# Fewer semaphore increments on the tensor engine: coarser hand-offs for the transform, reduction and hot look-up stages, and shifted one-hot building

A Trainium2 kernel in raw Bass, reviewed for correctness before it was run.

## The reference

~~~python
import numpy as np
import jax
import jax.numpy as jnp
def _softmax(x, axis=-1):
    return jax.nn.softmax(x, axis=axis)
def _gelu(x):
    return jax.nn.gelu(x, approximate=True)
def _silu(x):
    return jax.nn.silu(x)
def _sigmoid(x):
    return jax.nn.sigmoid(x)
def _layernorm(x, axis=-1, eps=1e-05):
    m = jnp.mean(x, axis=axis, keepdims=True)
    v = jnp.var(x, axis=axis, keepdims=True)
    return (x - m) / jnp.sqrt(v + eps)
def _scatter_add(tgt, idx, src, axis=0):
    return tgt.at[idx].add(src)
def _segment_sum(src, seg, n):
    return jax.ops.segment_sum(src, seg, n)
kernel_name = 'mk_dlrm_tower_d1_rec_r8_0105bd'
def setup_inputs(seed: int=0):
    np.random.seed(seed)
    _w = jnp.asarray
    def _rec_inputs():
        import jax
        import jax.numpy as jnp
        _tk = jax.random.key(seed)
        dense_ctx = jax.random.normal(jax.random.fold_in(_tk, 190), (2048, 16), jnp.float32)
        ids = jnp.stack([jax.random.randint(jax.random.fold_in(_tk, 200 + f), (2048,), 0, v, jnp.int32) for f, v in enumerate([1000, 1250, 1000, 12500, 1000, 125000, 12500, 1000, 1000, 12500, 12500, 1000, 125000, 1000, 125000, 1250, 125000, 1250, 1000, 1250, 1000, 125000, 125000, 1000, 12500, 125000, 1000, 12500, 1250, 12500, 1250, 1000, 1000, 1000, 1000, 1250, 1000, 1250, 1000, 1250])], axis=1)
        tbl_0 = 0.05 * jax.random.normal(jax.random.fold_in(_tk, 500 + 0), (1000, 32), jnp.float32)
        tbl_1 = 0.05 * jax.random.normal(jax.random.fold_in(_tk, 500 + 1), (1250, 32), jnp.float32)
        tbl_2 = 0.05 * jax.random.normal(jax.random.fold_in(_tk, 500 + 2), (1000, 32), jnp.float32)
        tbl_3 = 0.05 * jax.random.normal(jax.random.fold_in(_tk, 500 + 3), (12500, 32), jnp.float32)
        tbl_4 = 0.05 * jax.random.normal(jax.random.fold_in(_tk, 500 + 4), (1000, 32), jnp.float32)
        tbl_5 = 0.05 * jax.random.normal(jax.random.fold_in(_tk, 500 + 5), (125000, 32), jnp.float32)
        tbl_6 = 0.05 * jax.random.normal(jax.random.fold_in(_tk, 500 + 6), (12500, 32), jnp.float32)
        tbl_7 = 0.05 * jax.random.normal(jax.random.fold_in(_tk, 500 + 7), (1000, 32), jnp.float32)
        tbl_8 = 0.05 * jax.random.normal(jax.random.fold_in(_tk, 500 + 8), (1000, 32), jnp.float32)
        tbl_9 = 0.05 * jax.random.normal(jax.random.fold_in(_tk, 500 + 9), (12500, 32), jnp.float32)
        tbl_10 = 0.05 * jax.random.normal(jax.random.fold_in(_tk, 500 + 10), (12500, 32), jnp.float32)
        tbl_11 = 0.05 * jax.random.normal(jax.random.fold_in(_tk, 500 + 11), (1000, 32), jnp.float32)
        tbl_12 = 0.05 * jax.random.normal(jax.random.fold_in(_tk, 500 + 12), (125000, 32), jnp.float32)
        tbl_13 = 0.05 * jax.random.normal(jax.random.fold_in(_tk, 500 + 13), (1000, 32), jnp.float32)
        tbl_14 = 0.05 * jax.random.normal(jax.random.fold_in(_tk, 500 + 14), (125000, 32), jnp.float32)
        tbl_15 = 0.05 * jax.random.normal(jax.random.fold_in(_tk, 500 + 15), (1250, 32), jnp.float32)
        tbl_16 = 0.05 * jax.random.normal(jax.random.fold_in(_tk, 500 + 16), (125000, 32), jnp.float32)
        tbl_17 = 0.05 * jax.random.normal(jax.random.fold_in(_tk, 500 + 17), (1250, 32), jnp.float32)
        tbl_18 = 0.05 * jax.random.normal(jax.random.fold_in(_tk, 500 + 18), (1000, 32), jnp.float32)
        tbl_19 = 0.05 * jax.random.normal(jax.random.fold_in(_tk, 500 + 19), (1250, 32), jnp.float32)
        tbl_20 = 0.05 * jax.random.normal(jax.random.fold_in(_tk, 500 + 20), (1000, 32), jnp.float32)
        tbl_21 = 0.05 * jax.random.normal(jax.random.fold_in(_tk, 500 + 21), (125000, 32), jnp.float32)
        tbl_22 = 0.05 * jax.random.normal(jax.random.fold_in(_tk, 500 + 22), (125000, 32), jnp.float32)
        tbl_23 = 0.05 * jax.random.normal(jax.random.fold_in(_tk, 500 + 23), (1000, 32), jnp.float32)
        tbl_24 = 0.05 * jax.random.normal(jax.random.fold_in(_tk, 500 + 24), (12500, 32), jnp.float32)
        tbl_25 = 0.05 * jax.random.normal(jax.random.fold_in(_tk, 500 + 25), (125000, 32), jnp.float32)
        tbl_26 = 0.05 * jax.random.normal(jax.random.fold_in(_tk, 500 + 26), (1000, 32), jnp.float32)
        tbl_27 = 0.05 * jax.random.normal(jax.random.fold_in(_tk, 500 + 27), (12500, 32), jnp.float32)
        tbl_28 = 0.05 * jax.random.normal(jax.random.fold_in(_tk, 500 + 28), (1250, 32), jnp.float32)
        tbl_29 = 0.05 * jax.random.normal(jax.random.fold_in(_tk, 500 + 29), (12500, 32), jnp.float32)
        tbl_30 = 0.05 * jax.random.normal(jax.random.fold_in(_tk, 500 + 30), (1250, 32), jnp.float32)
        tbl_31 = 0.05 * jax.random.normal(jax.random.fold_in(_tk, 500 + 31), (1000, 32), jnp.float32)
        tbl_32 = 0.05 * jax.random.normal(jax.random.fold_in(_tk, 500 + 32), (1000, 32), jnp.float32)
        tbl_33 = 0.05 * jax.random.normal(jax.random.fold_in(_tk, 500 + 33), (1000, 32), jnp.float32)
        tbl_34 = 0.05 * jax.random.normal(jax.random.fold_in(_tk, 500 + 34), (1000, 32), jnp.float32)
        tbl_35 = 0.05 * jax.random.normal(jax.random.fold_in(_tk, 500 + 35), (1250, 32), jnp.float32)
        tbl_36 = 0.05 * jax.random.normal(jax.random.fold_in(_tk, 500 + 36), (1000, 32), jnp.float32)
        tbl_37 = 0.05 * jax.random.normal(jax.random.fold_in(_tk, 500 + 37), (1250, 32), jnp.float32)
        tbl_38 = 0.05 * jax.random.normal(jax.random.fold_in(_tk, 500 + 38), (1000, 32), jnp.float32)
        tbl_39 = 0.05 * jax.random.normal(jax.random.fold_in(_tk, 500 + 39), (1250, 32), jnp.float32)
        _rk = jax.random.fold_in(_tk, 7)
        W_top1 = 0.0354441 * jax.random.normal(jax.random.fold_in(_tk, 801), (796, 512), jnp.float32)
        W_top2 = 0.0441942 * jax.random.normal(jax.random.fold_in(_tk, 802), (512, 256), jnp.float32)
        W_top3 = 0.0625 * jax.random.normal(jax.random.fold_in(_tk, 803), (256, 1), jnp.float32)
        b_top1 = jnp.zeros((512,), jnp.float32)
        b_top2 = jnp.zeros((256,), jnp.float32)
        return (dense_ctx, ids, tbl_0, tbl_1, tbl_2, tbl_3, tbl_4, tbl_5, tbl_6, tbl_7, tbl_8, tbl_9, tbl_10, tbl_11, tbl_12, tbl_13, tbl_14, tbl_15, tbl_16, tbl_17, tbl_18, tbl_19, tbl_20, tbl_21, tbl_22, tbl_23, tbl_24, tbl_25, tbl_26, tbl_27, tbl_28, tbl_29, tbl_30, tbl_31, tbl_32, tbl_33, tbl_34, tbl_35, tbl_36, tbl_37, tbl_38, tbl_39, W_top1, b_top1, W_top2, b_top2, W_top3)
    dense_ctx, ids, tbl_0, tbl_1, tbl_2, tbl_3, tbl_4, tbl_5, tbl_6, tbl_7, tbl_8, tbl_9, tbl_10, tbl_11, tbl_12, tbl_13, tbl_14, tbl_15, tbl_16, tbl_17, tbl_18, tbl_19, tbl_20, tbl_21, tbl_22, tbl_23, tbl_24, tbl_25, tbl_26, tbl_27, tbl_28, tbl_29, tbl_30, tbl_31, tbl_32, tbl_33, tbl_34, tbl_35, tbl_36, tbl_37, tbl_38, tbl_39, W_top1, b_top1, W_top2, b_top2, W_top3 = _rec_inputs()
    def _L0_rec_setup():
        import jax, jax.numpy as jnp
        import numpy as np
        NUM_FIELDS = 40
        _I_IDX, _J_IDX = np.triu_indices(NUM_FIELDS, k=1)
        key = jax.random.key(seed)
        k1, k2 = jax.random.split(key)
        batch, num_fields, embed_dim = (1024, NUM_FIELDS, 32)
        num_interactions = num_fields * (num_fields - 1) // 2
        embeddings = jax.random.normal(k1, (batch, num_fields, embed_dim), dtype=jnp.float32)
        W = jax.random.normal(k2, (num_interactions, embed_dim, embed_dim), dtype=jnp.float32)
        return {'embeddings': embeddings, 'W': W}
    _L0_rec_all = _L0_rec_setup()
    _L0_rec_in = {k: v for k, v in _L0_rec_all.items() if k in ('W',)}
    del _L0_rec_all
    return {'dense_ctx': dense_ctx, 'ids': ids, 'tbl_0': tbl_0, 'tbl_1': tbl_1, 'tbl_2': tbl_2, 'tbl_3': tbl_3, 'tbl_4': tbl_4, 'tbl_5': tbl_5, 'tbl_6': tbl_6, 'tbl_7': tbl_7, 'tbl_8': tbl_8, 'tbl_9': tbl_9, 'tbl_10': tbl_10, 'tbl_11': tbl_11, 'tbl_12': tbl_12, 'tbl_13': tbl_13, 'tbl_14': tbl_14, 'tbl_15': tbl_15, 'tbl_16': tbl_16, 'tbl_17': tbl_17, 'tbl_18': tbl_18, 'tbl_19': tbl_19, 'tbl_20': tbl_20, 'tbl_21': tbl_21, 'tbl_22': tbl_22, 'tbl_23': tbl_23, 'tbl_24': tbl_24, 'tbl_25': tbl_25, 'tbl_26': tbl_26, 'tbl_27': tbl_27, 'tbl_28': tbl_28, 'tbl_29': tbl_29, 'tbl_30': tbl_30, 'tbl_31': tbl_31, 'tbl_32': tbl_32, 'tbl_33': tbl_33, 'tbl_34': tbl_34, 'tbl_35': tbl_35, 'tbl_36': tbl_36, 'tbl_37': tbl_37, 'tbl_38': tbl_38, 'tbl_39': tbl_39, 'W_top1': W_top1, 'b_top1': b_top1, 'W_top2': W_top2, 'b_top2': b_top2, 'W_top3': W_top3, 'L0_rec_W': _L0_rec_in['W']}
def reference(dense_ctx, ids, tbl_0, tbl_1, tbl_2, tbl_3, tbl_4, tbl_5, tbl_6, tbl_7, tbl_8, tbl_9, tbl_10, tbl_11, tbl_12, tbl_13, tbl_14, tbl_15, tbl_16, tbl_17, tbl_18, tbl_19, tbl_20, tbl_21, tbl_22, tbl_23, tbl_24, tbl_25, tbl_26, tbl_27, tbl_28, tbl_29, tbl_30, tbl_31, tbl_32, tbl_33, tbl_34, tbl_35, tbl_36, tbl_37, tbl_38, tbl_39, W_top1, b_top1, W_top2, b_top2, W_top3, L0_rec_W):
    import jax
    import jax.numpy as jnp
    def _L0_rec_ref(embeddings, W):
        import jax, jax.numpy as jnp
        import numpy as np
        NUM_FIELDS = 40
        _I_IDX, _J_IDX = np.triu_indices(NUM_FIELDS, k=1)
        vi = embeddings[:, _I_IDX, :]
        vj = embeddings[:, _J_IDX, :]
        return jnp.einsum('bke,kef,bkf->bk', vi, W, vj)
    e = jnp.stack([tbl_0[ids[:, 0]], tbl_1[ids[:, 1]], tbl_2[ids[:, 2]], tbl_3[ids[:, 3]], tbl_4[ids[:, 4]], tbl_5[ids[:, 5]], tbl_6[ids[:, 6]], tbl_7[ids[:, 7]], tbl_8[ids[:, 8]], tbl_9[ids[:, 9]], tbl_10[ids[:, 10]], tbl_11[ids[:, 11]], tbl_12[ids[:, 12]], tbl_13[ids[:, 13]], tbl_14[ids[:, 14]], tbl_15[ids[:, 15]], tbl_16[ids[:, 16]], tbl_17[ids[:, 17]], tbl_18[ids[:, 18]], tbl_19[ids[:, 19]], tbl_20[ids[:, 20]], tbl_21[ids[:, 21]], tbl_22[ids[:, 22]], tbl_23[ids[:, 23]], tbl_24[ids[:, 24]], tbl_25[ids[:, 25]], tbl_26[ids[:, 26]], tbl_27[ids[:, 27]], tbl_28[ids[:, 28]], tbl_29[ids[:, 29]], tbl_30[ids[:, 30]], tbl_31[ids[:, 31]], tbl_32[ids[:, 32]], tbl_33[ids[:, 33]], tbl_34[ids[:, 34]], tbl_35[ids[:, 35]], tbl_36[ids[:, 36]], tbl_37[ids[:, 37]], tbl_38[ids[:, 38]], tbl_39[ids[:, 39]]], axis=1)
    z = _L0_rec_ref(e, L0_rec_W)
    z = z.reshape(z.shape[0], -1)
    h = jnp.concatenate([z, dense_ctx], axis=1)
    h = jnp.maximum(h @ W_top1 + b_top1, 0.0)
    h = jnp.maximum(h @ W_top2 + b_top2, 0.0)
    y = h @ W_top3
    return y
_drawn_inputs = setup_inputs
def setup_inputs(seed=0):
    import zlib
    import numpy as np
    out = dict(_drawn_inputs(seed))
    spreads = {'b_top1': (0.0, 0.1), 'b_top2': (0.0, 0.1)}
    factors = {}
    for name, (base, spread) in spreads.items():
        noise = np.random.default_rng([zlib.crc32(name.encode()), seed]).standard_normal(out[name].shape)
        drawn = base * np.exp(spread * noise) if base else spread * noise
        out[name] = jnp.asarray(drawn.astype(out[name].dtype))
    for name, factor in factors.items():
        out[name] = (out[name] * factor).astype(out[name].dtype)
    return out
~~~

## The kernel before

This version passed the check below.

~~~python
import math
from contextlib import ExitStack
import numpy as np
import concourse.bass as bass
from concourse import mybir
F32 = mybir.dt.float32
BF16 = mybir.dt.bfloat16
I32 = mybir.dt.int32
I16 = mybir.dt.int16
ACT = mybir.ActivationFunctionType
ALU = mybir.AluOpType
PART = 128
BATCH, FIELDS, EMB, DENSE = 2048, 40, 32, 16
HID1, HID2 = 512, 256
CHUNK = 512
CHUNKS = BATCH // CHUNK
Q = PART // EMB
GROUPS = FIELDS // Q
GATHERS = CHUNK // EMB
PAIRS = FIELDS * (FIELDS - 1) // 2
PER_KT = EMB // Q
DENSE_ROW = Q * (PER_KT - 1)
M1, M2 = HID1 // PART, HID2 // PART
MIXES = ((0, 1, 1, 1), (0, 0, 0, 1), (1, 1, 0, 0))
def plan_quads():
    quads = []
    for p in range(GROUPS // 2):
        c, g = 2 * p, 2 * p + 1
        mix = [("mix", p, k) for k in range(len(MIXES))]
        both = [[(0, g, ("group", c)), (1, g, mix[2]), (2, c, mix[1]), (3, c, mix[1])],
                [(0, c, ("group", g)), (1, c, mix[0]), (3, g, ("group", g)), (2, g, mix[2])]]
        of_c = [[(r, c, ("group", other)) for r in range(Q)] for other in range(c)]
        of_g = [[(r, g, ("group", other)) for r in range(Q)] for other in range(c)]
        quads += of_c + of_g[:2] + both + of_g[2:]
    return quads
def fields_of(tile):
    if tile[0] == "group":
        return [tile[1] * Q + q for q in range(Q)]
    return [(2 * tile[1] + side) * Q + q for q, side in enumerate(MIXES[tile[2]])]
def groups_in(tile):
    return {field // Q for field in fields_of(tile)}
QUAD = plan_quads()
QUADS = len(QUAD)
TOTAL = CHUNKS * QUADS
KT = -(-QUADS // PER_KT)
assert QUADS % PER_KT < PER_KT and {frozenset((g * Q + r, f)) for quad in QUAD for r, g, tile in quad for f in fields_of(tile)
                                    if f != g * Q + r} == {frozenset((a, b)) for b in range(FIELDS) for a in range(b)}
def groups_of(n):
    return {g for g in range(GROUPS) for _, moving, tile in QUAD[n] if g == moving or g in groups_in(tile)}
def mixed_of(n):
    return next((tile[1] for _, _, tile in QUAD[n] if tile[0] == "mix"), None)
def first_quad(g):
    return next(n for n in range(QUADS) if g in groups_of(n))
def last_quad(g):
    return [n for n in range(QUADS) if g in groups_of(n)][-1]
MIXED = [[n for n in range(QUADS) if mixed_of(n) == p] for p in range(GROUPS // 2)]
ROW_SLOTS, ET_SLOTS, PROD_SLOTS, IDS_SLOTS = 4, 14, 3, 3
PAIR_BANKS = 3
TRANSPOSE_AHEAD = 1
LOADS = [(0, 3), (3, 10), (10, 21), (21, 36), (36, QUADS)]
LAYERS = [(KT, M1), (M1, M2), (M2, 1)]
MLP_OUTS = M1 + M2 + 1
MLP_STEPS = [(layer_, m_, k_) for layer_, (ins_, outs_) in enumerate(LAYERS)
             for m_ in range(outs_) for k_ in range(ins_)]
def mlp_out(layer, m):
    return sum(outs for _, outs in LAYERS[:layer]) + m
HOT_ROWS = 1000
HOT_FIELDS = [0, 2, 4, 7, 8, 11, 13, 18, 20, 23, 26, 31, 32, 33, 34, 36]
PERM = HOT_FIELDS + [f for f in range(FIELDS) if f not in HOT_FIELDS]
HOT_GROUPS = len(HOT_FIELDS) // Q
HOT_COUNT = (4, 4, 4, 2)
HOTS = [(t, g) for t in range(CHUNKS) for g in range(HOT_COUNT[t])]
GATHERED = [(t, g) for t in range(CHUNKS) for g in range(HOT_COUNT[t], GROUPS)]
UNITS, PARTS_OF = 8, 3
HOT_SLOTS = 4
SPLITS = [(g, part) for g in range(HOT_GROUPS) for part in range(PARTS_OF - 1)]
def batches(t, steps):
    tiles = {}
    for step in steps:
        tiles.setdefault(step[1:4], []).append(step)
    made = []
    for at, tile in enumerate(tiles.values()):
        if t == CHUNKS - 1:
            starts = list(range(0, len(tile) - (at == 0), 2))
        else:
            starts = list(range(0, len(tile) - 1, 2)) if t > 1 else [0, 4] if at < 2 else [0]
        made += [tile[a:b] for a, b in zip(starts, starts[1:] + [len(tile)])]
    return made
CYCLES = [(0,)] + [(at, at + 1) for at in range(1, TOTAL - 1, 2)] + [(TOTAL - 1,)]
def plan_sides():
    sides = {at: [] for at in range(TOTAL)}
    for h, at in ((2, 0), (3, 2)):
        for u in range(UNITS):
            sides[at + u // HOT_SLOTS].append(("hot", h, u))
    own = HOT_COUNT[0]
    units = [("hot", h, u) for h in range(own, own + HOT_COUNT[1]) for u in range(UNITS)]
    for k, unit in enumerate(units):
        sides[UNITS_FROM + k // 3 * 4 + k % 3].append(unit)
    for t in range(1, CHUNKS):
        steps = batches(t, [("mlp", t - 1) + step for step in MLP_STEPS])
        hots = [h for h, (t_, _) in enumerate(HOTS) if t_ == t + 1]
        twos = range(t * QUADS + 1, (t + 1) * QUADS, 2)
        blocks = []
        for batch in steps:
            blocks.append(batch)
            if batch[-1][2] == 0 and batch[-1][3] < len(hots) and batch[-1][4] == KT - 1:
                blocks += [(hots[batch[-1][3]], u) for u in range(0, UNITS, 2)]
        assert len(blocks) <= len(twos)
        for at, block in zip(twos, blocks):
            if isinstance(block, tuple):
                h, u = block
                sides[at].append(("hot", h, u))
                sides[at + 1].append(("hot", h, u + 1))
            else:
                sides[at] += block
    for k, n in enumerate(EARLY_AT):
        sides[(CHUNKS - 1) * QUADS + n].append(("mlp", CHUNKS - 1, 0, 0, k))
    return sides
UNITS_FROM = 7
EARLY_AT = (41, 41, 43, 45, 47)
SIDES = plan_sides()
def plan_look_ups():
    parts = {at: [] for at in range(TOTAL)}
    spread = 0
    for at, items in SIDES.items():
        for kind, *step in items:
            if kind == "hot":
                for part in range(PARTS_OF):
                    if HOTS[step[0]][0] == 1:
                        parts[UNITS_FROM + spread // 9 * 4 + max(0, spread % 9 - 1) // 2].append((*step, part))
                        spread += 1
                    else:
                        parts[at].append((*step, part))
    return parts
LOOK_UPS = plan_look_ups()
EARLY = [("mlp", CHUNKS - 1, 0, 0, k) for k in range(len(EARLY_AT))]
def by_scalar(h, u):
    t, g = HOTS[h]
    return [g > 1 and u == 5, ((h - HOT_COUNT[0]) * UNITS + u) % 3 > 0, u % 2 == 1][min(t, 2)]
def made_until(h, u, scalar):
    return sum(by_scalar(h_, u_) == scalar for h_ in range(len(HOTS)) for u_ in range(UNITS) if (h_, u_) <= (h, u))
MADE_AHEAD = 4
MAKES = {at: [] for at in range(TOTAL)}
MAKES[0] = [(2, u) for u in range(HOT_SLOTS, UNITS)]
for unit in range(UNITS):
    MAKES[3 if by_scalar(3, unit) else 1 + unit // HOT_SLOTS].append((3, unit))
for side_at, items in SIDES.items():
    for item in items:
        if item[0] == "hot" and HOTS[item[1]][0] > 1:
            MAKES[side_at - MADE_AHEAD].append(item[1:])
        elif item[0] == "hot" and HOTS[item[1]][0] == 1:
            MAKES[side_at - (2 if by_scalar(*item[1:]) else 4)].append(item[1:])
def steps_of(at):
    return [item for item in SIDES[at] if item[0] == "mlp"]
def use_of(item):
    return ("hot", item[1]) if item[0] == "hot" else ("mlp", item[1], mlp_out(item[2], item[3]))
USES = list(dict.fromkeys([("hot", 0), ("hot", 1)] + [use_of(item) for at in SIDES for item in SIDES[at]]))
USE_BEFORE = dict(zip(USES[1:], USES))
LAST_MADE = {unit[0]: at for at, made in MAKES.items() for unit in made}
IDS_AT = {}
for later in range(IDS_SLOTS + 2, len(HOTS)):
    IDS_AT.setdefault(LAST_MADE[later - IDS_SLOTS] + 2, []).append(later)
MIXED_AT = {t * QUADS + first_quad(2 * p + 1) - (2 if p == 0 else 0): (t, p) for t in range(CHUNKS) for p in range(GROUPS // 2)
            if (t, p) != (0, 0)}
FIRST_MIXES = [(0, 0, 0, 1), (0, 1, 0, 3), (0, 2, 2, 4), (1, 0, 1, 2), (1, 0, 2, 4), (1, 1, 3, 4), (1, 2, 0, 2)]
assert all({q for side_, k_, a, b in FIRST_MIXES if (side_, k_) == (side, k) for q in range(a, b)} ==
           {q for q in range(Q) if MIXES[k][q] == side} for side in range(2) for k in range(len(MIXES)))
PARTS_AT = [0, 6, 11]
TWO_WORK, STEP_WORK, UNIT_WORK, PRODUCT_WORK = 4.25, 0.86, 0.62, 1.15
FIRST_AHEAD, LAST_AHEAD = 23, 6
def plan_work():
    now, halves, begins = 0, [], []
    for cycle in CYCLES:
        items = [item[0] for at in cycle for item in SIDES[at]]
        end = now + TWO_WORK * len(cycle) / 2 + STEP_WORK * items.count("mlp") + UNIT_WORK * items.count("hot")
        end = max(end, now + 2 * len(cycle) * PRODUCT_WORK)
        begins += [now, end - 3 * PRODUCT_WORK][:len(cycle)]
        halves += [now + 1.5 * PRODUCT_WORK, now + 2.5 * PRODUCT_WORK, end - PRODUCT_WORK, end][:2 * len(cycle)]
        now = end
    return halves, begins
def plan_gathers():
    _, begins = plan_work()
    needed = [begins[t * QUADS + first_quad(g) - TRANSPOSE_AHEAD] - LAST_AHEAD for t, g in GATHERED]
    due, now = [], -FIRST_AHEAD
    while len(due) < GATHERS * len(GATHERED):
        pace, k = min(((needed[k] - now) / (GATHERS * (k + 1) - len(due)), k) for k in range(len(due) // GATHERS, len(GATHERED)))
        due += [now + pace * i for i in range(GATHERS * (k + 1) - len(due))]
        now = needed[k]
    return due
HALVES_DONE, GATHERS_DUE = plan_work()[0], plan_gathers()
def halves_due(k, m):
    return sum(done <= GATHERS_DUE[k * GATHERS + m] for done in HALVES_DONE)
def units_due(k, m):
    return math.floor(2 * UNITS * (1 + GATHERS_DUE[k * GATHERS + m] / (FIRST_AHEAD - 5)))
def wait(engine, semaphore, count):
    if count > 0:
        engine.wait_ge(semaphore, count)
def hots_until(t, g):
    return HOTS.index((t, g)) + 1
def gathered_until(t, g):
    return sum(h <= (t, g) for h in GATHERED)
def build(nc, ids, bases, table, hot_ids, hot_table, dense, wt, w1, b1, w2, b2, w3, out):
    ctx = ExitStack()
    with ctx:
        def sb(name, shape, dt=F32):
            return ctx.enter_context(nc.sbuf_tensor(name, shape, dt))
        def sem(name):
            return ctx.enter_context(nc.semaphore(name))
        weights = sb("weights", [PART, QUADS, PART])
        rows = sb("rows", [PART, ROW_SLOTS, CHUNK])
        eT = sb("eT", [PART, ET_SLOTS + len(MIXES), CHUNK])
        prods = sb("prods", [PART, PROD_SLOTS, Q, CHUNK])
        zs = sb("zs", [PART, 2, KT, CHUNK])
        h1s = sb("h1s", [PART, M1, CHUNK])
        h2s = sb("h2s", [PART, M2, CHUNK])
        y_s = sb("y_s", [PART, CHUNK // Q])
        w1s = sb("w1s", [PART, KT, HID1])
        w2s = sb("w2s", [PART, M1, HID2])
        w3s = sb("w3s", [PART, M2])
        b1s = sb("b1s", [PART, M1])
        b2s = sb("b2s", [PART, M2])
        idx = sb("idx", [PART, GROUPS, CHUNKS, GATHERS], I32)
        base = sb("base", [PART, GROUPS], I32)
        dense_s = sb("dense_s", [DENSE, CHUNK])
        ids16 = sb("ids16", [PART, IDS_SLOTS, Q, CHUNK], I16)
        code = sb("code", [PART, UNITS], I32)
        minus_code = sb("minus_code", [PART, UNITS])
        ones = sb("ones", [PART, 1])
        hot = sb("hot", [PART, HOT_SLOTS, Q, CHUNK], BF16)
        parts = sb("parts", [PART, HOT_GROUPS, PARTS_OF, Q * UNITS * EMB], BF16)
        select = sb("select", [PART, EMB + DENSE_ROW])
        place = sb("place", [DENSE, Q, EMB])
        tps = ctx.enter_context(nc.psum_tensor("tps", [PART, PAIR_BANKS, 2, CHUNK], F32))
        zps = ctx.enter_context(nc.psum_tensor("zps", [PART, CHUNK], F32))
        mlp_ps = ctx.enter_context(nc.psum_tensor("mlp_ps", [PART, CHUNK], F32))
        spare = zs[:, :, :, :].rearrange("p a k c -> p (a k c)")
        group_cols = Q * UNITS * EMB
        raw_parts = [spare[:, g * group_cols:(g + 1) * group_cols] for g in range(HOT_GROUPS)]
        part_of = [[parts[:, g, part, :] for part in range(PARTS_OF)] for g in range(HOT_GROUPS)]
        between_banks = [mlp_ps[:, :]] * MLP_OUTS
        last_banks = [mlp_ps[:, :]] + [tps[:, at // 2, at % 2, :] for at in range(MLP_OUTS - 1)]
        ids_loaded = sem("ids_loaded")
        ids_based = sem("ids_based")
        rows_gathered = [sem(f"rows_gathered{s}") for s in range(ROW_SLOTS)]
        w_loaded = [sem(f"w_loaded{s}") for s in range(len(LOADS))]
        hot_ids_loaded = [sem(f"hot_ids_loaded{s}") for s in range(IDS_SLOTS)]
        hot_table_loaded = [sem(f"hot_table_loaded{g}") for g in range(HOT_GROUPS)]
        rounded = sem("rounded")
        remainder = sem("remainder")
        hot_made_dve = sem("hot_made_dve")
        hot_made_act = sem("hot_made_act")
        codes_turned = sem("codes_turned")
        distances = sem("distances")
        hot_used = sem("hot_used")
        hot_drained = sem("hot_drained")
        code_built = sem("code_built")
        consts_built = sem("consts_built")
        place_built = sem("place_built")
        mlp_loaded = sem("mlp_loaded")
        dense_loaded = sem("dense_loaded")
        transposed = sem("transposed")
        mixed = sem("mixed")
        mixed_first = sem("mixed_first")
        t_filled = sem("t_filled")
        multiplied = sem("multiplied")
        reduced = sem("reduced")
        z_drained = sem("z_drained")
        mlp_filled = sem("mlp_filled")
        mlp_drained = sem("mlp_drained")
        y_stored = sem("y_stored")
        gather_order = list(dict.fromkeys(g for _, g in GATHERED))
        def based_at(g):
            return gather_order.index(g) + 1
        def slot_free(engine, k):
            if k >= ET_SLOTS:
                t, g = divmod(k - ET_SLOTS, GROUPS)
                engine.wait_ge(multiplied, 2 * (t * QUADS + last_quad(g) + 1))
        def slot_of(t, g):
            return (t * GROUPS + g) % ET_SLOTS
        def group_there(engine, t, g):
            if g < HOT_COUNT[t]:
                engine.wait_ge(hot_drained, hots_until(t, g))
            else:
                engine.wait_ge(transposed, gathered_until(t, g))
        def groups_there(engine, t, n):
            for g in sorted(groups_of(n)):
                if first_quad(g) == n:
                    group_there(engine, t, g)
        block = ctx.enter_context(nc.Block())
        @block.sync
        def _(sp):
            def load_ids(h):
                t, g = HOTS[h]
                if h >= IDS_SLOTS:
                    wait(sp, hot_made_dve, made_until(h - IDS_SLOTS, UNITS - 1, False))
                    wait(sp, hot_made_act, made_until(h - IDS_SLOTS, UNITS - 1, True))
                sp.dma_start(ids16[:, h % IDS_SLOTS].rearrange("p q c -> p (q c)"),
                             hot_ids[0, g, t].partition_broadcast(PART)).then_inc(hot_ids_loaded[h % IDS_SLOTS], 16)
            def load_dense(t):
                wait(sp, reduced, (t - 1) * QUADS + PER_KT * (KT - 1) + 1)
                sp.dma_start(dense_s[:, :], dense[:, t * CHUNK:(t + 1) * CHUNK]).then_inc(dense_loaded, 16)
            def load_weights(a, b):
                for (from_, to), loaded in list(zip(LOADS, w_loaded))[a:b]:
                    sp.dma_start(weights[:, from_:to, :], wt[:, from_:to, :]).then_inc(loaded, 16)
            def mix(t, p):
                for g in (2 * p, 2 * p + 1):
                    group_there(sp, t, g)
                t_, p_ = divmod(t * len(MIXED) + p - 1, len(MIXED))
                wait(sp, multiplied, 2 * (t_ * QUADS + MIXED[p_][-1] + 1))
                for k, sides in enumerate(MIXES):
                    for side in range(2):
                        part = slice(EMB * sides.index(side), EMB * (sides.index(side) + sides.count(side)))
                        sp.dma_start(eT[part, ET_SLOTS + k, :],
                                     eT[part, slot_of(t, 2 * p + side), :]).then_inc(mixed, 16)
            def load_table(g):
                sp.dma_start(raw_parts[g], hot_table[:, g]).then_inc(hot_table_loaded[g], 16)
            sp.dma_start(idx[:], ids).then_inc(ids_loaded, 16)
            sp.dma_start(base[:], bases).then_inc(ids_loaded, 16)
            load_table(0)
            load_ids(0)
            load_table(1)
            load_ids(1)
            load_weights(0, 1)
            load_table(2)
            load_ids(2)
            load_table(3)
            load_weights(1, 2)
            load_ids(3)
            load_weights(2, len(LOADS))
            load_ids(4)
            for dst, src in ((w1s, w1), (w2s, w2), (w3s, w3), (b1s, b1), (b2s, b2)):
                sp.dma_start(dst[:], src).then_inc(mlp_loaded, 16)
            load_dense(0)
            for at in range(TOTAL):
                for h in IDS_AT.get(at, []):
                    load_ids(h)
                if at in MIXED_AT:
                    mix(*MIXED_AT[at])
                if at > 0 and at % QUADS == 0:
                    load_dense(at // QUADS)
        @block.gpsimd
        def _(pool):
            pool.iota(code[:, :], pattern=[[1, UNITS]], base=0, channel_multiplier=UNITS).then_inc(code_built, 1)
            pool.memset(place[:, :, :], 0.0).then_inc(place_built, 1)
            pool.wait_ge(place_built, 1)
            pool.affine_select(out=place[:, :, DENSE_ROW:], in_=place[:, :, DENSE_ROW:], compare_op=ALU.not_equal,
                               fill=1.0, base=0, pattern=[[-Q, Q], [-1, Q]],
                               channel_multiplier=1).then_inc(place_built, 1)
            for k, (t, g) in enumerate(GATHERED):
                wait(pool, ids_based, based_at(g))
                wait(pool, transposed, k - ROW_SLOTS + 1)
                for m in range(GATHERS):
                    if m in PARTS_AT:
                        if GATHERS_DUE[k * GATHERS + m] < 0:
                            wait(pool, hot_used, units_due(k, m))
                        else:
                            wait(pool, multiplied, halves_due(k, m))
                    pool.indirect_dma_start(
                        rows[:, k % ROW_SLOTS, m * EMB:(m + 1) * EMB], None, table,
                        bass.IndirectOffsetOnAxis(ap=idx[:, g, t, m:m + 1], axis=0),
                    ).then_inc(rows_gathered[k % ROW_SLOTS], 16)
        @block.scalar
        def _(act):
            def split_at(g, part):
                return SPLITS.index((g, part)) + 1
            def drain_z(t, kt):
                if t == 0 and kt == 0:
                    act.wait_ge(remainder, len(SPLITS))
                act.wait_ge(reduced, t * QUADS + min((kt + 1) * PER_KT, QUADS))
                act.activation(zs[:, t % 2, kt, :], zps[:, :], ACT.Copy).then_inc(z_drained, 1)
            def drain_mlp(t, banks, layer, m):
                out_tile = mlp_out(layer, m)
                act.wait_ge(mlp_filled, t * MLP_OUTS + out_tile + 1)
                if layer < 2:
                    dst, bias = [(h1s, b1s), (h2s, b2s)][layer]
                    act.activation(dst[:, m, :], banks[out_tile], ACT.Relu,
                                   bias=bias[:, m:m + 1]).then_inc(mlp_drained, 1)
                else:
                    wait(act, y_stored, t * 16)
                    act.activation(y_s[:, :], banks[out_tile][:, 0:CHUNK // Q],
                                   ACT.Copy).then_inc(mlp_drained, 1)
                    act.wait_ge(mlp_drained, t * MLP_OUTS + MLP_OUTS)
                    act.dma_start(out[0:1, t * CHUNK:(t + 1) * CHUNK].rearrange("o (q b) -> (o q) b", q=Q),
                                  y_s[0:PART:EMB, :]).then_inc(y_stored, 16)
            def round_part(g, part):
                if part == 0:
                    act.wait_ge(hot_table_loaded[g], 16)
                else:
                    act.wait_ge(remainder, split_at(g, part - 1))
                act.activation(part_of[g][part], raw_parts[g], ACT.Copy).then_inc(rounded, 1)
            def make_unit(h, u):
                if u == [by_scalar(h, u_) for u_ in range(UNITS)].index(True):
                    act.wait_ge(hot_ids_loaded[h % IDS_SLOTS], 16 * (h // IDS_SLOTS + 1))
                act.wait_ge(hot_used, h * UNITS + u - HOT_SLOTS + 1)
                columns = hot[:, (h * UNITS + u) % HOT_SLOTS].rearrange("p q c -> p (q c)")
                act.activation(columns, ids16[:, h % IDS_SLOTS].rearrange("p q c -> p (q c)"), ACT.Abs,
                               bias=minus_code[:, u:u + 1]).then_inc(distances, 1)
                act.wait_ge(distances, made_until(h, u, True))
                act.activation(columns, columns, ACT.Relu, scale=-1.0, bias=ones[:, 0:1]).then_inc(hot_made_act, 1)
            def mix_first(side):
                act.wait_ge(hot_drained, side + 1)
                for side_, k, a, b in FIRST_MIXES:
                    if side_ == side:
                        part = slice(EMB * a, EMB * b)
                        act.activation(eT[part, ET_SLOTS + k, :], eT[part, slot_of(0, side), :],
                                       ACT.Copy).then_inc(mixed_first, 1)
            def drain_hot(h):
                t, g = HOTS[h]
                act.wait_ge(hot_used, (h + 1) * UNITS)
                slot_free(act, t * GROUPS + g)
                act.activation(eT[:, slot_of(t, g), :], mlp_ps[:, :], ACT.Copy).then_inc(hot_drained, 1)
            def drain_sums(at):
                if at >= 0 and (at % QUADS == QUADS - 1 or at % QUADS % PER_KT == PER_KT - 1):
                    drain_z(at // QUADS, at % QUADS // PER_KT)
            def drain_tiles(steps):
                for _, t, layer, m, k in steps:
                    if k == LAYERS[layer][0] - 1:
                        drain_mlp(t, between_banks, layer, m)
            round_part(0, 0)
            round_part(0, 1)
            act.wait_ge(code_built, 1)
            act.activation(minus_code[:, :], code[:, :], ACT.Copy, scale=-1.0).then_inc(codes_turned, 1)
            round_part(1, 0)
            round_part(1, 1)
            round_part(2, 0)
            drain_hot(0)
            mix_first(0)
            drain_hot(1)
            round_part(2, 1)
            mix_first(1)
            round_part(3, 0)
            act.wait_ge(codes_turned, 1)
            act.wait_ge(consts_built, 2 + Q)
            make_unit(2, 5)
            round_part(3, 1)
            for cycle in CYCLES:
                at = cycle[0]
                if at == QUADS + 1:
                    act.wait_ge(mlp_loaded, 16 * 5)
                units = [unit for quad in cycle for unit in MAKES[quad] if by_scalar(*unit) and unit != (2, 5)]
                for unit in units:
                    if HOTS[unit[0]][0] < 2:
                        make_unit(*unit)
                drain_tiles(steps_of(at))
                drain_sums(at - 1)
                if len(cycle) == 2:
                    drain_sums(at)
                for kind, *step in [item for quad in cycle for item in SIDES[quad]]:
                    if kind == "hot" and step[1] == UNITS - 1:
                        drain_hot(step[0])
                for unit in units:
                    if HOTS[unit[0]][0] > 1:
                        make_unit(*unit)
            drain_z(CHUNKS - 1, KT - 1)
            for layer, (_, outs) in enumerate(LAYERS):
                for m in range(outs):
                    drain_mlp(CHUNKS - 1, last_banks, layer, m)
            act.wait_ge(y_stored, 16 * CHUNKS)
        @block.vector
        def _(dve):
            def rest(g, part):
                dve.wait_ge(rounded, SPLITS.index((g, part)) + 1)
                if part == 1:
                    dve.wait_ge(remainder, SPLITS.index((g, 0)) + 1)
                dst = raw_parts[g] if part == 0 else part_of[g][2]
                dve.tensor_tensor(dst, raw_parts[g], part_of[g][part], ALU.subtract).then_inc(remainder, 1)
            def make_unit(h, u):
                if h == 0 and u == 0:
                    dve.wait_ge(code_built, 1)
                if u == [by_scalar(h, u_) for u_ in range(UNITS)].index(False):
                    dve.wait_ge(hot_ids_loaded[h % IDS_SLOTS], 16 * (h // IDS_SLOTS + 1))
                wait(dve, hot_used, h * UNITS + u - HOT_SLOTS + 1)
                dve.tensor_scalar(hot[:, (h * UNITS + u) % HOT_SLOTS], ids16[:, h % IDS_SLOTS],
                                  code[:, u:u + 1], None, ALU.is_equal).then_inc(hot_made_dve, 1)
            def transpose(k):
                t, g = GATHERED[k]
                dve.wait_ge(rows_gathered[k % ROW_SLOTS], (k // ROW_SLOTS + 1) * (16 * GATHERS))
                slot_free(dve, t * GROUPS + g)
                dve.transpose(eT[:, slot_of(t, g), :], rows[:, k % ROW_SLOTS, :]).then_inc(transposed, 1)
            dve.wait_ge(ids_loaded, 32)
            for g in gather_order:
                group = idx[:, g].rearrange("p t m -> p (t m)")
                dve.tensor_tensor(group, group, base[:, g:g + 1].to_broadcast([PART, CHUNKS * GATHERS]),
                                  ALU.add).then_inc(ids_based, 1)
            dve.memset(select[:, :], 0.0).then_inc(consts_built, 1)
            dve.wait_ge(consts_built, 1)
            for q in range(Q):
                dve.memset(select[EMB * q:EMB * (q + 1), DENSE_ROW + q:DENSE_ROW + q + 1],
                           1.0).then_inc(consts_built, 1)
            dve.memset(ones[:, :], 1.0).then_inc(consts_built, 1)
            rest(0, 0)
            for u in range(2):
                make_unit(0, u)
            rest(0, 1)
            for u in range(2, UNITS):
                make_unit(0, u)
                if u == 4:
                    rest(1, 0)
            rest(1, 1)
            for u in range(UNITS):
                make_unit(1, u)
            rest(2, 0)
            for u in range(HOT_SLOTS):
                make_unit(2, u)
            rest(2, 1)
            done = 0
            for at in range(TOTAL):
                t, n = divmod(at, QUADS)
                ahead = min(at + TRANSPOSE_AHEAD, TOTAL - 1)
                ahead = (ahead // QUADS, max(max(groups_of(n)) for n in range(ahead % QUADS + 1)))
                while done < len(GATHERED) and GATHERED[done] <= ahead:
                    transpose(done)
                    done += 1
                groups_there(dve, t, n)
                if mixed_of(n) is not None:
                    if at < 2:
                        dve.wait_ge(mixed_first, len(FIRST_MIXES))
                    else:
                        dve.wait_ge(mixed, 16 * 2 * len(MIXES) * (t * len(MIXED) + mixed_of(n)))
                for half in range(2):
                    a, b = [slot_of(t, tile[1]) if tile[0] == "group" else ET_SLOTS + tile[2]
                            for _, _, tile in QUAD[n][2 * half:2 * half + 2]]
                    tiles = eT[:, a, :].unsqueeze(1).to_broadcast([PART, 2, CHUNK]) if a == b else eT[:, a:b + 1:b - a, :]
                    dve.wait_ge(t_filled, 2 * at + half + 1)
                    dve.tensor_tensor(prods[:, at % PROD_SLOTS, 2 * half:2 * half + 2, :],
                                      tps[:, (2 * at + half) % PAIR_BANKS, :, :], tiles, ALU.mult).then_inc(multiplied, 1)
                if at == 0:
                    rest(3, 0)
                for unit in MAKES[at]:
                    if not by_scalar(*unit):
                        make_unit(*unit)
                if at == 0:
                    rest(3, 1)
        @block.tensor
        def _(pe):
            def transform(at):
                t, n = divmod(at, QUADS)
                if t == 0 and n in [a for a, _ in LOADS]:
                    pe.wait_ge(w_loaded[[a for a, _ in LOADS].index(n)], 16)
                groups_there(pe, t, n)
                for half in range(2):
                    wait(pe, multiplied, 2 * at + half - PAIR_BANKS + 1)
                    for bank, (r, g, _) in enumerate(QUAD[n][2 * half:2 * half + 2]):
                        part = slice(EMB * r, EMB * (r + 1))
                        last = pe.matmul(tps[:, (2 * at + half) % PAIR_BANKS, bank, :], weights[part, n, :],
                                         eT[part, slot_of(t, g), :], start=True, stop=True)
                    last.then_inc(t_filled, 1)
            def add_dense(t):
                pe.wait_ge(dense_loaded, 16 * (t + 1))
                if t == 0:
                    pe.wait_ge(place_built, 2)
                for r in range(Q):
                    pe.matmul(zps[EMB * r:EMB * (r + 1), :], place[:, r, :],
                              dense_s[:, :], start=True, stop=False)
            def reduce(at):
                t, n = divmod(at, QUADS)
                kt, slot = divmod(n, PER_KT)
                if slot == 0:
                    wait(pe, z_drained, t * KT + kt)
                    if kt == KT - 1:
                        add_dense(t)
                pe.wait_ge(multiplied, 2 * at + 2)
                off = DENSE_ROW - Q * slot
                for bank, (r, _, _) in enumerate(QUAD[n]):
                    last = pe.matmul(zps[EMB * r:EMB * (r + 1), :], select[:, off:off + EMB],
                                     prods[:, at % PROD_SLOTS, bank, :],
                                     start=kt < KT - 1 and slot == 0, stop=slot == PER_KT - 1 or n == QUADS - 1)
                last.then_inc(reduced, 1)
            def bank_free(use):
                kind, *before = USE_BEFORE[use]
                if kind == "hot":
                    pe.wait_ge(hot_drained, before[0] + 1)
                else:
                    pe.wait_ge(mlp_drained, before[0] * MLP_OUTS + before[1] + 1)
            def look_up(h, u, part):
                t, g = HOTS[h]
                at = h * UNITS + u
                if part == 0:
                    if u == 0 and h > 0:
                        bank_free(("hot", h))
                    if by_scalar(h, u):
                        pe.wait_ge(hot_made_act, made_until(h, u, True))
                    else:
                        pe.wait_ge(hot_made_dve, made_until(h, u, False))
                if t == 0 and u == 0:
                    if part < 2:
                        pe.wait_ge(rounded, SPLITS.index((g, part)) + 1)
                    else:
                        pe.wait_ge(remainder, SPLITS.index((g, 1)) + 1)
                for q in range(Q):
                    col = (q * UNITS + u) * EMB
                    last = pe.matmul(mlp_ps[EMB * q:EMB * (q + 1), :], part_of[g][part][:, col:col + EMB],
                                     hot[:, at % HOT_SLOTS, q, :], start=u == 0 and part == 0,
                                     stop=u == UNITS - 1 and part == PARTS_OF - 1)
                if part == PARTS_OF - 1:
                    last.then_inc(hot_used, 1)
            def look_ups(at):
                for step in LOOK_UPS[at]:
                    look_up(*step)
            def mlp(t, banks, layer, m, k):
                out_tile = mlp_out(layer, m)
                if k == 0 and banks is between_banks:
                    bank_free(("mlp", t, out_tile))
                if m == 0 and layer > 0:
                    pe.wait_ge(mlp_drained, t * MLP_OUTS + mlp_out(layer - 1, k) + 1)
                if layer == 0 and m == 0:
                    pe.wait_ge(z_drained, t * KT + k + 1)
                end = k == LAYERS[layer][0] - 1
                if layer < 2:
                    last = pe.matmul(banks[out_tile], [w1s, w2s][layer][:, k, m * PART:(m + 1) * PART],
                                     [zs[:, t % 2, k, :], h1s[:, k % M1, :]][layer], start=k == 0, stop=end)
                else:
                    for q in range(Q):
                        last = pe.matmul(banks[out_tile][EMB * q:EMB * q + 1, 0:CHUNK // Q], w3s[:, k:k + 1],
                                         h2s[:, k, q * CHUNK // Q:(q + 1) * CHUNK // Q], start=k == 0, stop=end)
                if end:
                    last.then_inc(mlp_filled, 1)
            for h in range(2):
                for u in range(UNITS):
                    for part in range(PARTS_OF):
                        look_up(h, u, part)
            pe.wait_ge(consts_built, 1 + Q)
            for cycle in CYCLES:
                at = cycle[0]
                steps = steps_of(at)
                if at == QUADS + 1:
                    pe.wait_ge(mlp_loaded, 16 * 5)
                together = len(steps) > 0
                transform(at)
                if not together and at > 0:
                    reduce(at - 1)
                for _, t, layer, m, k in steps:
                    mlp(t, between_banks, layer, m, k)
                look_ups(at)
                if len(cycle) == 2:
                    transform(at + 1)
                if together:
                    reduce(at - 1)
                if len(cycle) == 2:
                    reduce(at)
                    look_ups(at + 1)
            reduce(TOTAL - 1)
            wait(pe, mlp_drained, (CHUNKS - 1) * MLP_OUTS)
            for layer, (ins, outs) in enumerate(LAYERS):
                for k in range(ins):
                    for m in range(outs):
                        if ("mlp", CHUNKS - 1, layer, m, k) not in EARLY:
                            mlp(CHUNKS - 1, last_banks, layer, m, k)
def kernel(**inputs):
    import concourse.bacc as bacc
    from concourse.bass_utils import run_bass_kernel_spmd
    x = {name: np.asarray(a) for name, a in inputs.items()}
    ids = x["ids"][:, PERM].reshape(CHUNKS, GATHERS, EMB, GROUPS, Q).transpose(4, 2, 3, 0, 1)
    ids = ids.reshape(PART, GROUPS, CHUNKS, GATHERS)
    tables = [x[f"tbl_{f}"] for f in range(FIELDS)]
    first = np.cumsum([0] + [len(a) for a in tables[:-1]], dtype=np.int32)
    bases = np.repeat(first[PERM].reshape(GROUPS, Q).T, EMB, axis=0)
    hot_ids = np.ascontiguousarray(x["ids"][:, HOT_FIELDS]).view(np.int16)
    hot_ids = hot_ids.reshape(CHUNKS, CHUNK, HOT_GROUPS, Q, 2).transpose(4, 2, 0, 3, 1)
    hot_table = np.zeros((HOT_GROUPS, Q, PART * UNITS, EMB), tables[0].dtype)
    for at, f in enumerate(HOT_FIELDS):
        hot_table[at // Q, at % Q, :HOT_ROWS] = tables[f]
    hot_table = hot_table.reshape(HOT_GROUPS, Q, PART, UNITS * EMB).transpose(2, 0, 1, 3)
    number = {}
    for a in range(FIELDS):
        for b in range(a + 1, FIELDS):
            number[a, b] = len(number)
    w = x["L0_rec_W"]
    wt = np.zeros((Q, EMB, QUADS, Q, EMB), w.dtype)
    w1 = np.zeros((KT, PART, HID1), x["W_top1"].dtype)
    met = set()
    for n in range(QUADS):
        for r, g, tile in QUAD[n]:
            for q, place in enumerate(fields_of(tile)):
                a, b = PERM[place], PERM[g * Q + r]
                if a == b or number[min(a, b), max(a, b)] in met:
                    continue
                met.add(number[min(a, b), max(a, b)])
                k = number[min(a, b), max(a, b)]
                wt[r, :, n, q, :] = w[k].T if a < b else w[k]
                w1[n // PER_KT, EMB * r + Q * (n % PER_KT) + q] = x["W_top1"][k]
    for d in range(DENSE):
        w1[KT - 1, EMB * (d // Q) + DENSE_ROW + d % Q] = x["W_top1"][PAIRS + d]
    arrays = {
        "ids": ids,
        "bases": bases,
        "table": np.concatenate(tables),
        "hot_ids": hot_ids.reshape(2, HOT_GROUPS, CHUNKS, Q * CHUNK),
        "hot_table": hot_table.reshape(PART, HOT_GROUPS, Q * UNITS * EMB),
        "dense": x["dense_ctx"].T,
        "wt": wt.reshape(PART, QUADS, PART),
        "w1": w1.transpose(1, 0, 2),
        "b1": x["b_top1"].reshape(M1, PART).T,
        "w2": x["W_top2"].reshape(M1, PART, HID2).transpose(1, 0, 2),
        "b2": x["b_top2"].reshape(M2, PART).T,
        "w3": x["W_top3"].reshape(M2, PART).T,
    }
    arrays = {f"in_{name}": np.ascontiguousarray(a) for name, a in arrays.items()}
    nc = bacc.Bacc("TRN2", target_bir_lowering=False, num_devices=1)
    aps = {name: nc.dram_tensor(name, a.shape, mybir.dt.from_np(a.dtype), kind="ExternalInput").ap()
           for name, a in arrays.items()}
    out = nc.dram_tensor("out_y", (BATCH, 1), F32, kind="ExternalOutput").ap()
    build(nc, aps["in_ids"], aps["in_bases"], aps["in_table"], aps["in_hot_ids"],
          aps["in_hot_table"], aps["in_dense"], aps["in_wt"],
          aps["in_w1"], aps["in_b1"], aps["in_w2"], aps["in_b2"], aps["in_w3"], out.rearrange("b o -> o b"))
    r = run_bass_kernel_spmd(nc, [arrays], core_ids=[0])
    return r.results[0]["out_y"]
~~~

## The change

The change removes increments that the tensor engine does not need to post. `t_filled` now counts whole quads instead of halves. `reduced` counts finished 8-quad sums instead of quads, and hot look-ups signal per unit only in chunk 0, with a new `hot_filled` once per hot group. For later chunks, reuse of a one-hot slot is inferred from a later transform's `t_filled` count. The vector engine builds its one-hot units for chunks 2 and 3 one quad later, so that this count is already met when it asks.

~~~diff
--- before.py
+++ after.py
@@ -136,8 +136,10 @@
 EARLY = [("mlp", CHUNKS - 1, 0, 0, k) for k in range(len(EARLY_AT))]
 def by_scalar(h, u):
     t, g = HOTS[h]
     return [g > 1 and u == 5, ((h - HOT_COUNT[0]) * UNITS + u) % 3 > 0, u % 2 == 1][min(t, 2)]
+def looked_up_at(h, u):
+    return next(at for at in range(TOTAL) if (h, u, PARTS_OF - 1) in LOOK_UPS[at])
 def made_until(h, u, scalar):
     return sum(by_scalar(h_, u_) == scalar for h_ in range(len(HOTS)) for u_ in range(UNITS) if (h_, u_) <= (h, u))
 MADE_AHEAD = 4
 MAKES = {at: [] for at in range(TOTAL)}
@@ -146,9 +148,9 @@
     MAKES[3 if by_scalar(3, unit) else 1 + unit // HOT_SLOTS].append((3, unit))
 for side_at, items in SIDES.items():
     for item in items:
         if item[0] == "hot" and HOTS[item[1]][0] > 1:
-            MAKES[side_at - MADE_AHEAD].append(item[1:])
+            MAKES[side_at - MADE_AHEAD + (not by_scalar(*item[1:]))].append(item[1:])
         elif item[0] == "hot" and HOTS[item[1]][0] == 1:
             MAKES[side_at - (2 if by_scalar(*item[1:]) else 4)].append(item[1:])
 def steps_of(at):
     return [item for item in SIDES[at] if item[0] == "mlp"]
@@ -190,9 +192,9 @@
 HALVES_DONE, GATHERS_DUE = plan_work()[0], plan_gathers()
 def halves_due(k, m):
     return sum(done <= GATHERS_DUE[k * GATHERS + m] for done in HALVES_DONE)
 def units_due(k, m):
-    return math.floor(2 * UNITS * (1 + GATHERS_DUE[k * GATHERS + m] / (FIRST_AHEAD - 5)))
+    return math.floor(2 * (UNITS - 1) * (1 + GATHERS_DUE[k * GATHERS + m] / (FIRST_AHEAD - 5)))
 def wait(engine, semaphore, count):
     if count > 0:
         engine.wait_ge(semaphore, count)
 def hots_until(t, g):
@@ -251,8 +253,9 @@
         hot_made_act = sem("hot_made_act")
         codes_turned = sem("codes_turned")
         distances = sem("distances")
         hot_used = sem("hot_used")
+        hot_filled = sem("hot_filled")
         hot_drained = sem("hot_drained")
         code_built = sem("code_built")
         consts_built = sem("consts_built")
         place_built = sem("place_built")
@@ -274,8 +277,17 @@
         def slot_free(engine, k):
             if k >= ET_SLOTS:
                 t, g = divmod(k - ET_SLOTS, GROUPS)
                 engine.wait_ge(multiplied, 2 * (t * QUADS + last_quad(g) + 1))
+        def unit_free(engine, h, u):
+            h_, u_ = divmod(h * UNITS + u - HOT_SLOTS, UNITS)
+            if h_ >= 0 and HOTS[h_][0] == 0:
+                if u_ == UNITS - 1:
+                    engine.wait_ge(hot_filled, h_ + 1)
+                else:
+                    engine.wait_ge(hot_used, h_ * (UNITS - 1) + u_ + 1)
+            elif h_ >= 0:
+                engine.wait_ge(t_filled, looked_up_at(h_, u_) + 2)
         def slot_of(t, g):
             return (t * GROUPS + g) % ET_SLOTS
         def group_there(engine, t, g):
             if g < HOT_COUNT[t]:
@@ -296,9 +308,9 @@
                     wait(sp, hot_made_act, made_until(h - IDS_SLOTS, UNITS - 1, True))
                 sp.dma_start(ids16[:, h % IDS_SLOTS].rearrange("p q c -> p (q c)"),
                              hot_ids[0, g, t].partition_broadcast(PART)).then_inc(hot_ids_loaded[h % IDS_SLOTS], 16)
             def load_dense(t):
-                wait(sp, reduced, (t - 1) * QUADS + PER_KT * (KT - 1) + 1)
+                wait(sp, reduced, t * KT)
                 sp.dma_start(dense_s[:, :], dense[:, t * CHUNK:(t + 1) * CHUNK]).then_inc(dense_loaded, 16)
             def load_weights(a, b):
                 for (from_, to), loaded in list(zip(LOADS, w_loaded))[a:b]:
                     sp.dma_start(weights[:, from_:to, :], wt[:, from_:to, :]).then_inc(loaded, 16)
@@ -365,9 +377,9 @@
                 return SPLITS.index((g, part)) + 1
             def drain_z(t, kt):
                 if t == 0 and kt == 0:
                     act.wait_ge(remainder, len(SPLITS))
-                act.wait_ge(reduced, t * QUADS + min((kt + 1) * PER_KT, QUADS))
+                act.wait_ge(reduced, t * KT + kt + 1)
                 act.activation(zs[:, t % 2, kt, :], zps[:, :], ACT.Copy).then_inc(z_drained, 1)
             def drain_mlp(t, banks, layer, m):
                 out_tile = mlp_out(layer, m)
                 act.wait_ge(mlp_filled, t * MLP_OUTS + out_tile + 1)
@@ -390,9 +402,9 @@
                 act.activation(part_of[g][part], raw_parts[g], ACT.Copy).then_inc(rounded, 1)
             def make_unit(h, u):
                 if u == [by_scalar(h, u_) for u_ in range(UNITS)].index(True):
                     act.wait_ge(hot_ids_loaded[h % IDS_SLOTS], 16 * (h // IDS_SLOTS + 1))
-                act.wait_ge(hot_used, h * UNITS + u - HOT_SLOTS + 1)
+                unit_free(act, h, u)
                 columns = hot[:, (h * UNITS + u) % HOT_SLOTS].rearrange("p q c -> p (q c)")
                 act.activation(columns, ids16[:, h % IDS_SLOTS].rearrange("p q c -> p (q c)"), ACT.Abs,
                                bias=minus_code[:, u:u + 1]).then_inc(distances, 1)
                 act.wait_ge(distances, made_until(h, u, True))
@@ -405,9 +417,9 @@
                         act.activation(eT[part, ET_SLOTS + k, :], eT[part, slot_of(0, side), :],
                                        ACT.Copy).then_inc(mixed_first, 1)
             def drain_hot(h):
                 t, g = HOTS[h]
-                act.wait_ge(hot_used, (h + 1) * UNITS)
+                act.wait_ge(hot_filled, h + 1)
                 slot_free(act, t * GROUPS + g)
                 act.activation(eT[:, slot_of(t, g), :], mlp_ps[:, :], ACT.Copy).then_inc(hot_drained, 1)
             def drain_sums(at):
                 if at >= 0 and (at % QUADS == QUADS - 1 or at % QUADS % PER_KT == PER_KT - 1):
@@ -468,9 +480,9 @@
                 if h == 0 and u == 0:
                     dve.wait_ge(code_built, 1)
                 if u == [by_scalar(h, u_) for u_ in range(UNITS)].index(False):
                     dve.wait_ge(hot_ids_loaded[h % IDS_SLOTS], 16 * (h // IDS_SLOTS + 1))
-                wait(dve, hot_used, h * UNITS + u - HOT_SLOTS + 1)
+                unit_free(dve, h, u)
                 dve.tensor_scalar(hot[:, (h * UNITS + u) % HOT_SLOTS], ids16[:, h % IDS_SLOTS],
                                   code[:, u:u + 1], None, ALU.is_equal).then_inc(hot_made_dve, 1)
             def transpose(k):
                 t, g = GATHERED[k]
@@ -520,9 +532,10 @@
                 for half in range(2):
                     a, b = [slot_of(t, tile[1]) if tile[0] == "group" else ET_SLOTS + tile[2]
                             for _, _, tile in QUAD[n][2 * half:2 * half + 2]]
                     tiles = eT[:, a, :].unsqueeze(1).to_broadcast([PART, 2, CHUNK]) if a == b else eT[:, a:b + 1:b - a, :]
-                    dve.wait_ge(t_filled, 2 * at + half + 1)
+                    if half == 0:
+                        dve.wait_ge(t_filled, at + 1)
                     dve.tensor_tensor(prods[:, at % PROD_SLOTS, 2 * half:2 * half + 2, :],
                                       tps[:, (2 * at + half) % PAIR_BANKS, :, :], tiles, ALU.mult).then_inc(multiplied, 1)
                 if at == 0:
                     rest(3, 0)
@@ -543,9 +556,9 @@
                     for bank, (r, g, _) in enumerate(QUAD[n][2 * half:2 * half + 2]):
                         part = slice(EMB * r, EMB * (r + 1))
                         last = pe.matmul(tps[:, (2 * at + half) % PAIR_BANKS, bank, :], weights[part, n, :],
                                          eT[part, slot_of(t, g), :], start=True, stop=True)
-                    last.then_inc(t_filled, 1)
+                last.then_inc(t_filled, 1)
             def add_dense(t):
                 pe.wait_ge(dense_loaded, 16 * (t + 1))
                 if t == 0:
                     pe.wait_ge(place_built, 2)
@@ -564,9 +577,10 @@
                 for bank, (r, _, _) in enumerate(QUAD[n]):
                     last = pe.matmul(zps[EMB * r:EMB * (r + 1), :], select[:, off:off + EMB],
                                      prods[:, at % PROD_SLOTS, bank, :],
                                      start=kt < KT - 1 and slot == 0, stop=slot == PER_KT - 1 or n == QUADS - 1)
-                last.then_inc(reduced, 1)
+                if slot == PER_KT - 1 or n == QUADS - 1:
+                    last.then_inc(reduced, 1)
             def bank_free(use):
                 kind, *before = USE_BEFORE[use]
                 if kind == "hot":
                     pe.wait_ge(hot_drained, before[0] + 1)
@@ -591,9 +605,11 @@
                     col = (q * UNITS + u) * EMB
                     last = pe.matmul(mlp_ps[EMB * q:EMB * (q + 1), :], part_of[g][part][:, col:col + EMB],
                                      hot[:, at % HOT_SLOTS, q, :], start=u == 0 and part == 0,
                                      stop=u == UNITS - 1 and part == PARTS_OF - 1)
-                if part == PARTS_OF - 1:
+                if part == PARTS_OF - 1 and u == UNITS - 1:
+                    last.then_inc(hot_filled, 1)
+                elif part == PARTS_OF - 1 and t == 0:
                     last.then_inc(hot_used, 1)
             def look_ups(at):
                 for step in LOOK_UPS[at]:
                     look_up(*step)
~~~

## The check

The check is the build for the chip, then a run in the instruction-level simulator with its race detector on. The run must end, and the outputs must be finite and agree with the reference within bounds. The ways it can end:

A. it passes
B. a data race: two accesses to the same memory (SBUF, PSUM or DRAM) that nothing orders, a PSUM bank conflict among them
C. a semaphore race: a wait that different increments can meet, or an increment or clear that is not ordered with a wait and can change what the wait sees
D. deadlock or hang: instructions wait on each other for ever, whether the build finds the cycle, the simulator stops, or the run times out
E. NaN or inf turns up in an output or on the way
F. wrong values: finite, but they differ from the reference by more than the check allows
G. a read of memory that was never written or still holds another tile's data, or an access out of bounds
H. the build refuses the kernel: no space, an operand or instruction that the hardware rules do not allow, or a check of the builder such as low-precision accumulation
I. the chip stops the program with an error

## The review, before the run

Basic counts: `plan_quads` gives 50 quads, KT = 7, TOTAL = 200. HOTS has h 0–3 in chunk 0, 4–7 in chunk 1, 8–11 in chunk 2 and 12–13 in chunk 3.

**Least trusted: hot slot reuse through `t_filled`.** `unit_free` waits `t_filled >= looked_up_at(h_, u_) + 2`, so transform(L+1) has finished.
- For the first quad of a cycle, PE runs `look_ups(at)` before `transform(at + 1)`. For the second quad, `look_ups(at + 1)` ends the cycle and the next transform follows. Transform(L+1) therefore always comes after the reads at L; a `+ 1` would have been a race.
- `looked_up_at` keys on the last part, which matters in chunk 1 where a unit's parts spread over quads.
- The argument needs PE program order to count as order. The earlier version already relied on that: the only guard on `prods[at % PROD_SLOTS]` against `reduce(at-3)` is `t_filled`.

**Can that wait deadlock?** Transform(L+1) needs `multiplied` up to half 0 of quad L.
- Chunk 1, DVE: unit k=3i is made at quad 3+4i. Unit k−4 has L = 2+4i, so the wait is 4+4i, already met by `t_filled >= at + 1`.
- Chunk 1, ACT: k=3i+1 is made in cycle (5+4i, 6+4i) and needs transform(4+4i). k=3i+2 is made in cycle (7+4i, 8+4i) and needs transform(6+4i). Both lie in earlier PE cycles, whose needs ACT has already served.
- Chunks 2 and 3, DVE: (8,4) is made at 56 and (8,0) is looked up at 55, so the wait is 57, already observed.
- Chunks 2 and 3, ACT: (8,5) is made at the end of cycle (55,56) and (8,1) is looked up at 56. The wait of 58 is transform(57), first in the next PE cycle. ACT's drains for its cycle precede these makes, so PE gets there.

**Chunk 0 counts.** `hot_used` rises at units 0–6 of h 0–3: 1–7, 8–14, 15–21, 22–28. `h_ * (UNITS - 1) + u_ + 1` matches: (2,5) waits 16, (3,5) waits 23, and (4,0) waits 26 for (3,4). Unit 7 uses `hot_filled >= h_ + 1`. Negative predecessors give h_ = −1 and no wait. `units_due` is at most 14, which the two opening groups reach without any gather.

**`hot_filled`.** It rises once per h on the last matmul of unit 7, and `drain_hot` waits h+1. In cycle (15,16), `drain_hot(4)` waits for `look_ups(17)`. Unit k=8, also read there, is made earlier in the same ACT cycle, and `drain_sums(15)` comes before the drain. No cycle results.

**`t_filled` per quad.** Half 1 of transform(at) needs `multiplied >= 2*at - 1`, which DVE has given before it waits. One wait covers both halves. The three `tps` pairs are still guarded by the unchanged `multiplied` wait, so no bank conflict arises.

**`reduced`.** It rises at n = 7, 15, 23, 31, 39, 47, 49: seven per chunk. `drain_z` waits `t * KT + kt + 1`, and the last one waits 28 of 28. `load_dense(t)` waits `t * KT`, which includes the `add_dense` of quad 48. SP stalls until reduce(49), which needs transform(50) but no later SP work; mix (1,0) was issued at 48 and the next mix is at 54.

**MAKES shift.** The vector unit moves from s−4 to s−3, and its scalar partner is already at s−3. `LAST_MADE` and `IDS_AT` do not move. Order by (h,u) within each engine is kept, so `made_until` stays valid.

**Other points.**
- No old reader of `hot_used`, `reduced` or `t_filled` keeps the former scale.
- Each changed semaphore has one incrementing engine.
- - One more semaphore leaves the total under the 256 on the core, of which some are reserved.
- Shapes, dtypes, matmul flags and arithmetic are untouched, so values and written memory stay the same.

Chances: A 93%, B 2%, C 1%, D 2%, E 0.3%, F 0.7%, G 0.4%, H 0.4%, I 0.2%.

Forecast: A.

## The result

The version passed the check. It also gave the right result on a Trainium2 chip.

## Which parts matter

Each of these was run through the same check:

- the change without its part at lines 394 to 409 (from `act.wait_ge(hot_used, h * UNITS + u - HOT_SLOTS + 1)`) of the kernel before: deadlocked ("DeadlockException: Deadlock detected! / simulate(): machine quiescent with 21 timeline(s) still parked — deadlock: /   core 0 I-1676: parked on SemWait { wait: SyncWait { sync_type: semaphore, id: 124, ant_name: Some("hot_used"), wait_mode: sem_ge_imm, wait_value: Some(8), wait_reg: None }, receive_overhead_ns: 8 }")
- the change without its part at lines 547 to 595 (from `last.then_inc(t_filled, 1)`) of the kernel before: deadlocked ("DeadlockException: Deadlock detected! / simulate(): machine quiescent with 22 timeline(s) still parked — deadlock: /   core 0 I-1676: parked on SemWait { wait: SyncWait { sync_type: semaphore, id: 125, ant_name: Some("hot_filled"), wait_mode: sem_ge_imm, wait_value: Some(1), wait_reg: None }, receive_overhead_ns: 8 }")

## Why

**The new hot semaphore is consistent at both ends.** A unit's last part now posts to at most one of two places. Unit 7 takes `if part == PARTS_OF - 1 and u == UNITS - 1:` and raises `hot_filled`. In chunk 0, units 0 to 6 raise `hot_used`. All readers follow: `unit_free` uses `h_ * (UNITS - 1) + u_ + 1` or `h_ + 1`, `drain_hot` uses `act.wait_ge(hot_filled, h + 1)`, and the gather pacing on `hot_used` takes the rescaled `units_due`.

The two runs with a part left out decide this place.
- **Scalar part left out.** `drain_hot(0)` waits again for `hot_used` 8. On the tensor engine, units 0 to 6 of group 0 bring that count to 7, and unit 7 raises `hot_filled` instead. The next look-up, of unit 0 of group 1, first runs `bank_free`, which waits for `hot_drained` 1. That comes only from `drain_hot(0)`. The eighth increment lies behind that wait. The message shows `hot_used` parked at 8.
- **Tensor part left out.** Nothing raises `hot_filled`. `drain_hot(0)` waits for 1, and the tensor engine stops at the same `bank_free`. The message shows `hot_filled` parked at 1.

**Slot reuse in later chunks rests on tensor program order.** `unit_free` waits `t_filled >= looked_up_at(h_, u_) + 2`, which means transform(L+1) has finished. In a two-quad cycle the order is transform(at), look_ups(at), transform(at+1), reduce(at), look_ups(at+1), with reduce(at-1) either before look_ups(at) or just before reduce(at). Reads at L therefore precede transform(L+1) in both positions. With `+ 1`, the count is met by transform(L), which comes before the reads, so a new one-hot could overwrite a slot still being read (not run).

**The wait is reachable.** In chunk 1 the unit k=3i is made by the vector engine at quad 3+4i. Its predecessor k−4 was, from i = 2 on (the predecessors for i = 0 and 1 lie in chunk 0), last read at 2+4i, so the wait is 4+4i, which `dve.wait_ge(t_filled, at + 1)` has already met. At the seam, unit (8,0) is made at quad 52 and follows unit (7,4), last read at 45, so it waits for 47.

The shift in `MAKES` looks like a timing matter. Without it, (8,4) would be made at 55 and wait for transform(56), whose half 1 needs `multiplied` 111, already given by half 0 of quad 55. That would cost a stall but close no cycle (not run).

**One transform count per quad covers both halves.** The increment sits after both halves, and the vector engine waits once, before half 0. Half 1 of transform(at) needs `multiplied` 2·at−1, which is half 0 of the previous quad, so the later signal closes no cycle. Leaving the increment per half while the reader waits `at + 1` would let the vector engine read banks too early (not run by itself: the second run stopped before it could show).

**Sums.** `reduced` rises at n = 7, 15, 23, 31, 39, 47 and 49, seven per chunk. `drain_z` waits `t * KT + kt + 1`, at most 28. `load_dense` waits `t * KT`, which covers `add_dense` of the previous chunk.

The evidence does not isolate the `+ 2`, the coarser `t_filled`, the coarser `reduced` or the shift. Those rest on the counts above and on the clean pass.

## On a chip

Reusing a one-hot slot on the word of a later transform needs matmuls to finish in issue order on the silicon. The Trainium skill, page "TensorE: Matmul & The Clock Gate", says they start and end in strict order, and the chip run gave the right result. Nothing shown tells how many chip runs were made.

## The review in hindsight

The forecast was right. The deciding step was to turn `looked_up_at(h_, u_) + 2` into "transform(L+1) has finished" and to check it against both positions in a cycle, noting that `+ 1` would have been a race. It then counted that the wait is reachable for each engine.

The line "No old reader of `hot_used`, `reduced` or `t_filled` keeps the former scale" is the check that the two left-out runs bear on: each leaves one end of the `hot_used` and `hot_filled` split unchanged, and each deadlocks at `drain_hot(0)`.

One small gap: for chunks 2 and 3 it worked out only (8,4) and (8,5), and not the seam units (8,0) to (8,3), whose predecessors lie in chunk 1. The seam holds: the four waits are 47, 48, 49 and 51, none beyond transform(50), and the units are made at quads 52 and 54.

## What to carry to other kernels

When some increments of a semaphore are removed or moved to another one, list every waiter and recount its threshold; the two runs show that changing only one end stops the kernel at the first group. When a wait is replaced by one on a later instruction of the same engine, write out that engine's program order and confirm that the signalling instruction comes after the last read in every position of the loop. Confirm also that the engine finishes such instructions in issue order, as matmuls do and DMAs on one queue need not. Then check that neither this later instruction nor one queued before it needs what the waiter has yet to do.
